# A change to a kernel

A Trainium2 kernel in raw Bass. Each change is traced through the code before it is run; then its result is given, and at the end why.

## The inputs

From the reference program:

~~~python
kernel_name = 'mk_vit_tower_cls_d1_tok_img1024_r4_167cc9'
~~~

The reference program's inputs, by name, type and shape:

~~~text
x: float32 [32, 3, 96, 96]
cls_tok: float32 [1, 1, 256]
L0_tok_W: float32 [768, 256]
L0_tok_b: float32 [256]
L0_tok_cls_token: float32 [1, 1, 256]
L0_tok_pos_emb: float32 [37, 256]
L0_attn_qkv_w: float32 [768, 256]
L0_attn_qkv_b: float32 [768]
L0_attn_o_w: float32 [256, 256]
L0_attn_o_b: float32 [256]
L0_attn_q_norm_w: float32 [16]
L0_attn_q_norm_b: float32 [16]
L0_attn_k_norm_w: float32 [16]
L0_attn_k_norm_b: float32 [16]
L0_ffn_w_gate: int32 [768, 256]
L0_ffn_w_up: int32 [768, 256]
L0_ffn_w_down: int32 [256, 768]
~~~

## The kernel

This version passes the check below. Parts that the changes do not touch are left out, as marked.

~~~python
from contextlib import ExitStack
import concourse.bass as bass
from concourse import mybir
from concourse.alu_op_type import AluOpType as ALU
ACT = mybir.ActivationFunctionType
F32 = mybir.dt.float32
F16 = mybir.dt.float16
I32 = mybir.dt.int32
AX = mybir.AxisListType
P = 128
BANK = 512
IMAGES, CH, SIDE, PATCH = 32, 3, 96, 16
GRID = SIDE // PATCH
EMB = 256
KE = EMB // P
TOK = GRID * GRID + 2
FEAT = CH * PATCH * PATCH
KF = FEAT // P
HALF = PATCH // 2
GI = 3
GT = GI * TOK
NG = -(-IMAGES // GI)
LAST_ROWS = (IMAGES - GI * (NG - 1)) * TOK
XIMG = 16
XROWS = XIMG * GRID
XTILES = IMAGES // XIMG
HEADS, HD = 16, 16
QKV = 3 * EMB
HG = 2
HR = P // HG // HD
PAIR = 2 * TOK
NPAIR = HEADS // 2
HID = 768
MT = HID // P
CG = 2
NCH = -(-NG // CG)
LN_EPS = 1e-5
RSQRT_MAGIC = float(0x5F3759DF)
NEWTON_TURNS = 3
FFN_SLOT = 3
NEWTON_OPS = 3 * NEWTON_TURNS + 1
QUANT = 1.0 / 127.0
XSCALE = 2.0 ** 11
HSCALE = 2.0 ** -3
# ... lines 45 to 47 left out
        self.buf = c % 2
        self.turn = i + c // 2
        self.real = not isinstance(self.n, int) or 0 <= self.n < NG
# ... lines 51 to 54 left out
        self.real = not known or 0 <= self.n < NCH
        self.groups = min(CG, NG - CG * self.n) if known else CG
def positive(n):
    return not isinstance(n, int) or n > 0
def vit_kernel(nc, x, cls_tok, w_emb, b_emb, cls_token, pos_emb, qkv_w, qkv_b, o_w, o_b,
               qn_w, qn_b, kn_w, kn_b, w_gate, w_up, w_down, out):
    with ExitStack() as ctx:
        def sb(name, shape, dt=F32):
            return ctx.enter_context(nc.sbuf_tensor(name, shape, dt))
        def sem(name):
            return ctx.enter_context(nc.semaphore(name))
        ident = sb("ident", [P, P])
        ident16 = sb("ident16", [P, P], F16)
        xrow = sb("xrow", [P, XTILES, CH, PATCH, GRID, PATCH])
        xcut = sb("xcut", [P, CH, 2, GRID, HALF * PATCH])
        xpt = sb("xpt", [P, KF, (NG + 1) * GI, TOK])
        xs = sb("xs", [P, 2, KF, GT])
# ... lines 72 to 74 left out
        wo_raw = sb("wo_raw", [P, KE, EMB])
        wo = sb("wo", [P, KE, EMB])
        wmean = sb("wmean", [P, KE, 2 * HEADS])
        bqkv = sb("bqkv", [P, QKV])
        bmean = sb("bmean", [P, 2 * HEADS])
        bo = sb("bo", [P, EMB])
        tok_pos = sb("tok_pos", [P, EMB])
        tok_add = sb("tok_add", [P, EMB])
        lnp = sb("lnp", [P, 4])
        par = sb("par", [P, HR])
        klnw = sb("klnw", [P, HR])
        klnb = sb("klnb", [P, HR])
        mhalf = sb("mhalf", [P, 1])
# ... lines 88 to 119 left out
        wraw = xrow.rearrange("p t c a w b -> p t (c a w b)")[:, 0].bitcast(I32).rearrange("p (n e) -> p n e", n=3)
        w16 = sb("w16", [P, 3, MT * EMB], F16)
# ... lines 122 to 129 left out
        def bank(name):
            return ctx.enter_context(nc.psum_tensor(name, [P, BANK], F32))
        score_ps = ctx.enter_context(nc.psum_tensor("score_ps", [P, HG, BANK], F32))
        spare_ps = ctx.enter_context(nc.psum_tensor("spare_ps", [P, 2, BANK], F32))
        gu_ps, acc_ps = spare_ps[:, 0], spare_ps[:, 1]
        ptq_ps0, ptq_ps1, out_ps, emb_ps = bank("ptq_ps0"), bank("ptq_ps1"), bank("out_ps"), bank("emb_ps")
        x_banks = [score_ps[:, 0], score_ps[:, 1], spare_ps[:, 0], spare_ps[:, 1]]
        x_loaded = [sem(f"x_loaded{t}") for t in range(XTILES)]
        wemb_loaded, wqkv_loaded, wo_loaded = sem("wemb_loaded"), sem("wqkv_loaded"), sem("wo_loaded")
        ffn_loaded = [sem(f"ffn_loaded{i}") for i in range(3)]
        rows_loaded, cols_loaded = sem("rows_loaded"), sem("cols_loaded")
        ident_zero, ident_ready, ident16_ready = sem("ident_zero"), sem("ident_ready"), sem("ident16_ready")
        rows_zeroed, xpt_zeroed, qm_zeroed = sem("rows_zeroed"), sem("xpt_zeroed"), sem("qm_zeroed")
        consts_ready, par_ready, tok_added, qkv_w_centred = sem("consts_ready"), sem("par_ready"), sem("tok_added"), sem("qkv_w_centred")
        means_done, bmeans_done, kln_ready = sem("means_done"), sem("bmeans_done"), sem("kln_ready")
        xcut_ready = sem("xcut_ready")
        xt_done, xt_evac_act, xt_evac_dve = sem("xt_done"), sem("xt_evac_act"), sem("xt_evac_dve")
        wt_done, wt_evac = sem("wt_done"), sem("wt_evac")
        xs_loaded = [sem(f"xs_loaded{b}") for b in range(2)]
        v_moved = [sem(f"v_moved{b}") for b in range(2)]
        emb_done, x1t_done, qkv_done = sem("emb_done"), sem("x1t_done"), sem("qkv_done")
        qkt_done, scores_done, pt_done = sem("qkt_done"), sem("scores_done"), sem("pt_done")
        v2_free, o_done, x2t_done = sem("v2_free"), sem("o_done"), sem("x2t_done")
        h_ready, stats1_done, mv1_done, ve1_done = sem("h_ready"), sem("stats1_done"), sem("mv1_done"), sem("ve1_done")
        rstd1_done, xn1_done = sem("rstd1_done"), sem("xn1_done")
# ... lines 155 to 163 left out
        w16_ready, fwt_done, fwt_evac = sem("w16_ready"), sem("fwt_done"), sem("fwt_evac")
# ... lines 165 to 168 left out
        FW_SETS = MT * KE
        FW_BATCH = 4
        QKT_EVACS = 1 + HR
        XT_WP = 3
        XT_BATCHES = KF * (GRID // XT_WP)
        W_BATCHES = (QKV // P) * KE // 4 + KE * KE // 4
        AHEAD, BEHIND = 2, 2
        steady = (NG - AHEAD - FFN_SLOT) // 2
        def x_bank(n):
            return x_banks[n % 4] if n < XT_BATCHES else x_banks[2 + n % 2]
        def slots(eng, run_slot, before_slot):
            for s in range(-AHEAD, FFN_SLOT):
                before_slot.get(s, lambda: None)()
                run_slot(0, s)
            with eng.Fori(0, steady) as i:
                run_slot(i, FFN_SLOT)
                run_slot(i, FFN_SLOT + 1)
            for s in range(FFN_SLOT + 2 * steady, FFN_SLOT + 2 * NCH):
                run_slot(0, s)
        def x_turned(n):
            return x_bank(n)[:, 0:XT_WP * XROWS].rearrange("p (wp b hp) -> p wp b hp", wp=XT_WP, b=XIMG)
        def x_patches(n):
            t, f, w0 = n // XT_BATCHES, n % XT_BATCHES // (GRID // XT_WP), n % (GRID // XT_WP) * XT_WP
            tokens = xpt[:, f, t * XIMG:(t + 1) * XIMG, 2:TOK]
            return tokens.rearrange("p b (hp wp) -> p wp b hp", wp=GRID)[:, w0:w0 + XT_WP]
        block = ctx.enter_context(nc.Block())
        @block.sync
        def _(sp):
            x_dram = x.rearrange("b c (hp p1) w -> b hp c (p1 w)", p1=PATCH)
            xrow_flat = xrow.rearrange("p t c a w b -> p t c (a w b)")
            def load_x(t):
                for c in range(CH):
                    sp.dma_start(xrow_flat[0:XROWS, t, c], x_dram[t * XIMG:(t + 1) * XIMG, :, c]).then_inc(x_loaded[t], 16)
            load_x(0)
            sp.dma_start(wqkv_raw[:], qkv_w.rearrange("(t p) k -> p t k", p=P)).then_inc(wqkv_loaded, 16)
            sp.dma_start(wo_raw[:], o_w.rearrange("(t p) k -> p t k", p=P)).then_inc(wo_loaded, 16)
            w_dram = w_emb.rearrange("(h p c) e -> p h (c e)", h=2, p=P)
            for hh in range(2):
                sp.dma_start(wemb[:, :, hh, :], w_dram[:, hh].rearrange("p (c e) -> p c e", c=CH)).then_inc(wemb_loaded, 16)
            for n, v in enumerate((qn_w, qn_b, kn_w, kn_b)):
                sp.dma_start(lnp[:, n:n + 1], v.partition_broadcast(P // HD).rearrange("r (d a) -> r d a", a=1)).then_inc(cols_loaded, 16)
            load_x(1)
            sp.wait_ge(xcut_ready, KF)
            for n, w in enumerate((w_gate, w_up)):
                sp.dma_start(wraw[:, n].rearrange("p (t k) -> p t k", t=MT), w.rearrange("(t p) k -> p t k", p=P)).then_inc(ffn_loaded[n], 16)
            sp.dma_start(wraw[:, 2].rearrange("p (t k) -> p t k", t=KE), w_down.rearrange("(t p) k -> p t k", p=P)).then_inc(ffn_loaded[2], 16)
            def move_v(g):
                if not g.real:
                    return
                count = g.n + 1
                sp.wait_ge(v_ready, count)
                sp.wait_ge(v2_free, count)
                for im in range(GI):
                    for hp in range(2):
                        sp.dma_start(v2[hp * TOK:(hp + 1) * TOK, g.buf, im, hp * HD:(hp + 1) * HD], vt[im * TOK:(im + 1) * TOK, g.buf, hp]).then_inc(v_moved[g.buf], 16)
            def slot(i, s):
                move_v(Group(i, s + 1))
            slots(sp, slot, {})
            for c in range(NCH):
                sp.wait_ge(acc_free, c + 2)
                for g in range(c * CG, min((c + 1) * CG, NG)):
                    rows = GT if g < NG - 1 else LAST_ROWS
                    sp.dma_start(out_rows[g * GT:g * GT + rows], h2[0:rows, g]).then_inc(y_stored, 16)
            sp.wait_ge(y_stored, 16 * NG)
        @block.gpsimd
        def _(pool):
            nc.gpsimd.memset(ident[:], 0.0).then_inc(ident_zero, 1)
            pool.wait_ge(ident_zero, 1)
            nc.gpsimd.affine_select(out=ident[:], in_=ident[:], compare_op=ALU.not_equal, fill=1.0, base=0,
                                    pattern=[[-1, P]], channel_multiplier=1).then_inc(ident_ready, 1)
            nc.gpsimd.memset(tok_pos[:], 0.0).then_inc(rows_zeroed, 1)
            nc.gpsimd.memset(xpt[:, :, IMAGES:(NG + 1) * GI, :], 0.0)
            nc.gpsimd.memset(xpt[:, :, 0:IMAGES, 0:2], 0.0).then_inc(xpt_zeroed, 1)
            nc.gpsimd.memset(mhalf[:], -0.5).then_inc(consts_ready, 1)
            nc.gpsimd.memset(qm[:], 0.0).then_inc(qm_zeroed, 1)
            for b in range(2):
                nc.gpsimd.memset(v2[:, b], 0.0).then_inc(v2_free, 1)
            pool.wait_ge(rows_zeroed, 1)
            for im in range(GI):
                r = im * TOK
                pool.dma_start(tok_pos[r + 1:r + TOK], pos_emb).then_inc(rows_loaded, 16)
                pool.dma_start(tok_add[r:r + 1], cls_tok.rearrange("a b e -> (a b) e")).then_inc(rows_loaded, 16)
                pool.dma_start(tok_add[r + 1:r + 2], cls_token.rearrange("a b e -> (a b) e")).then_inc(rows_loaded, 16)
                pool.dma_start(tok_add[r + 2:r + TOK], b_emb.partition_broadcast(TOK - 2)).then_inc(rows_loaded, 16)
            pool.dma_start(bqkv[0:GT], qkv_b.partition_broadcast(GT)).then_inc(rows_loaded, 16)
            pool.dma_start(bo[0:GT], o_b.partition_broadcast(GT)).then_inc(rows_loaded, 16)
            def residual(g):
                if not g.real:
                    return
                pool.wait_ge(h_ready, g.n + 1)
                nc.gpsimd.tensor_tensor(h2[0:GT, g.n], h_emb[0:GT, g.buf], bo[0:GT], ALU.add).then_inc(res_ready, 1)
            def rstd_of_tokens(g):
                if not g.real:
                    return
                pool.wait_ge(ve1_done, g.n + 1)
                nc.gpsimd.tensor_tensor(rstd1[0:GT, g.buf:g.buf + 1], ve1[0:GT, g.buf:g.buf + 1],
                                        mhalf[0:GT], ALU.pow).then_inc(rstd1_done, 1)
            def rstd_of_residual(g):
                if not g.real:
                    return
                pool.wait_ge(ve2_done, g.n + 1)
                nc.gpsimd.tensor_tensor(rstd2[0:GT], ve2[0:GT], mhalf[0:GT], ALU.pow).then_inc(rstd2_done, 1)
            def keep_residual(g):
                if not g.real:
                    return
                pool.wait_ge(h2_ready, g.n + 1)
                nc.gpsimd.tensor_copy(h2[0:GT, g.n], hcur[0:GT]).then_inc(h2_kept, 1)
            def norm_qk(g):
# ... lines 277 to 280 left out
                nc.gpsimd.tensor_tensor(view, view, rstd_qk[0:GT, g.buf].unsqueeze(2).to_broadcast([GT, 2 * HEADS, HD]),
                                        ALU.mult).then_inc(qkn_done, 1)
            def norm_probs(g):
                if not g.real:
                    return
                pool.wait_ge(rsum_done, g.n + 1)
                view = prob[0:GT, g.buf].rearrange("p j h k -> p (j h) k")
                nc.gpsimd.tensor_tensor(view, view, rsum[0:GT, g.buf].unsqueeze(2).to_broadcast([GT, HEADS, TOK]),
                                        ALU.mult).then_inc(probs_ready, 1)
            pool.wait_ge(rows_loaded, 16 * (4 * GI + 2))
            def low_hidden(c, m):
                if not c.real:
                    return
                n, T = c.n * MT + m, c.groups * GT
                pool.wait_ge(hhi_done, n + 1)
                nc.gpsimd.tensor_tensor(hlo[:, m % 2, 0:T], hf[:, m % 2, 0:T], hhi[:, m % 2, 0:T], ALU.subtract).then_inc(hlo_done, 1)
            def slot(i, s):
                c, first = Chunk(i, s), s % 2 == 1
                rstd_of_tokens(Group(i, s + 2))
                residual(Group(i, s + 2))
                norm_qk(Group(i, s + 1))
                if first:
                    low_hidden(c, 0)
                    norm_probs(Group(i, s))
                    low_hidden(c, 1)
                    rstd_of_residual(Group(i, s - 1))
                    keep_residual(Group(i, s - 1))
                    low_hidden(c, 2)
                else:
                    low_hidden(c, 3)
                    low_hidden(c, 4)
                    norm_probs(Group(i, s))
                    low_hidden(c, 5)
                    rstd_of_residual(Group(i, s - 1))
                    keep_residual(Group(i, s - 1))
            def cast_ffn_weights():
                for w in range(3):
                    pool.wait_ge(ffn_loaded[w], 16)
                    nc.gpsimd.tensor_copy(w16[:, w], wraw[:, w]).then_inc(w16_ready, 1)
            slots(pool, slot, {1: cast_ffn_weights})
        @block.tensor
        def _(pe):
            pe.wait_ge(ident_ready, 1)
            def turn_x(t):
                n = t * XT_BATCHES
                for f in range(KF):
                    pe.wait_ge(xcut_ready, t * KF + f + 1)
                    for w0 in range(0, GRID, XT_WP):
                        used = n - 4 if t == 0 else n - 2
                        if used >= 0:
                            pe.wait_ge(xt_evac_dve if used % 2 else xt_evac_act, used // 2 + 1)
                        for w in range(XT_WP):
                            mm = pe.transpose(x_bank(n)[:, w * XROWS:(w + 1) * XROWS], xcut[0:XROWS, f // 2, f % 2, w0 + w],
                                              ident[0:XROWS, 0:XROWS])
                        mm.then_inc(xt_done, 1)
                        n += 1
            turn_x(0)
            pe.wait_ge(wqkv_loaded, 16)
            pe.wait_ge(wo_loaded, 16)
            m = 0
            for raw, tiles, step in ((wqkv_raw, QKV // P, 3), (wo_raw, KE, KE)):
                for k in range(KE):
                    for r0 in range(0, tiles, step):
                        if m >= 2:
                            pe.wait_ge(wt_evac, m - 1)
                        for r in range(step):
                            mm = pe.transpose((ptq_ps0, ptq_ps1)[m % 2][:, r * P:(r + 1) * P], raw[:, r0 + r, k * P:(k + 1) * P], ident[:])
                        mm.then_inc(wt_done, 1)
                        m += 1
            pe.wait_ge(wemb_loaded, 32)
            pe.wait_ge(qkv_w_centred, 3)
            pe.wait_ge(wt_evac, 6)
            def embed(g):
                if not g.real:
                    return
                pe.wait_ge(xs_loaded[g.buf], 16 * (g.turn + 1))
                if positive(g.n - 1):
                    pe.wait_ge(qkt_evac, QKT_EVACS * (g.n - 1))
                for f in range(KF):
                    mm = pe.matmul(emb_ps[0:GT, 0:EMB], xs[:, g.buf, f], wemb[:, f // 2, f % 2], start=(f == 0), stop=(f == KF - 1))
                mm.then_inc(emb_done, 1)
            def turn_xn1(g):
                if not g.real:
# ... lines 364 to 444 left out
            def gate_up(c, m):
                if not c.real:
                    return
                T = c.groups * GT
# ... lines 449 to 457 left out
            def down(c, m):
                if not c.real:
                    return
                pe.wait_ge(hhi_done, c.n * MT + m + 1)
                pe.wait_ge(hlo_done, c.n * MT + m + 1)
                if m == 0:
                    pe.wait_ge(acc_free, c.n + 1)
                for q in range(c.groups):
                    for part in (hhi, hlo):
                        mm = pe.matmul(acc_ps[0:GT, q * EMB:(q + 1) * EMB], part[:, m % 2, q * GT:(q + 1) * GT], wdt[:, m],
                                       start=(m == 0 and q == 0 and part is hhi), stop=(m == MT - 1 and part is hlo), skip_group_check=True)
                mm.then_inc(down_done, 1)
            def slot(i, s):
                c, first = Chunk(i, s), s % 2 == 1
                embed(Group(i, s + 2))
                if not first:
                    down(c, 1)
                    down(c, 2)
                    gate_up(c, 3)
                turn_probs(Group(i, s - 1))
                turn_xn2(Group(i, s - 2))
                scores(Group(i, s))
                if first:
                    gate_up(c, 0)
                else:
                    down(c, 3)
                    gate_up(c, 4)
                turn_xn1(Group(i, s + 2))
                attend(Group(i, s - 1))
                if not first:
                    gate_up(c, 5)
                turn_qk(Group(i, s + 1))
                project_qkv(Group(i, s + 2))
                if first:
                    gate_up(c, 1)
                    down(c, 0)
                else:
                    down(c, 4)
                    down(c, 5)
                project_out(Group(i, s - 1))
                if first:
                    gate_up(c, 2)
            def turn_ffn_weights():
                pe.wait_ge(ident16_ready, 1)
                pe.wait_ge(w16_ready, 3)
                for b in range(3 * FW_SETS // FW_BATCH):
                    if b == 0:
                        pe.wait_ge(xt_evac_act, XTILES * XT_BATCHES // 2)
                        pe.wait_ge(xt_evac_dve, XTILES * XT_BATCHES // 2)
                    if b >= 2:
                        pe.wait_ge(fwt_evac, b - 1)
                    for q in range(FW_BATCH):
                        w, n = divmod(b * FW_BATCH + q, FW_SETS)
                        src = w16[:, w, n * P:(n + 1) * P]
                        mm = pe.transpose(spare_ps[:, b % 2].bitcast(F16)[:, q * P:(q + 1) * P], src, ident16[:])
                    mm.then_inc(fwt_done, 1)
            slots(pe, slot, {0: lambda: turn_x(1), 1: turn_ffn_weights})
        @block.scalar
        def _(act):
            def evac_x(t):
                for n in range(t * XT_BATCHES, (t + 1) * XT_BATCHES, 2):
                    act.wait_ge(xt_done, n + 1)
                    nc.scalar.copy(x_patches(n), x_turned(n)).then_inc(xt_evac_act, 1)
            evac_x(0)
            for m in range(4):
                act.wait_ge(wt_done, m + 1)
                nc.scalar.copy(wqkv[:, m // 2, (m % 2) * 3 * P:(m % 2 + 1) * 3 * P], (ptq_ps0, ptq_ps1)[m % 2][:, 0:3 * P]).then_inc(wt_evac, 1)
            for m in range(4, 6):
                act.wait_ge(wt_done, m + 1)
                nc.scalar.copy(wo[:, m - 4], (ptq_ps0, ptq_ps1)[m % 2][:, 0:EMB]).then_inc(wt_evac, 1)
            act.wait_ge(xt_evac_act, XT_BATCHES // 2)
            act.wait_ge(xt_evac_dve, XT_BATCHES // 2)
            act.wait_ge(xpt_zeroed, 1)
            act.wait_ge(kln_ready, 1)
            act.wait_ge(qm_zeroed, 1)
            def load_xs(g):
                if not g.real:
                    return
                if positive(g.n - 1):
                    act.wait_ge(emb_done, g.n - 1)
                act.dma_start(xs[:, g.buf], xpt.rearrange("p k b t -> p k (b t)")[:, :, bass.ds(g.n * GT, GT)]).then_inc(xs_loaded[g.buf], 16)
            def evac_pt(g):
                if not g.real:
                    return
                if positive(g.n):
                    act.wait_ge(v2_free, g.n + 2)
                for b in range(2):
                    act.wait_ge(pt_done, 2 * g.n + b + 1)
                    nc.scalar.copy(pt[:, b * 4:(b + 1) * 4], (ptq_ps0, ptq_ps1)[b][0:PAIR, 0:4 * GT].rearrange("p (c t) -> p c t", c=4)).then_inc(pt_evac, 1)
            def exponentials(g):
                if not g.real:
# ... lines 549 to 588 left out
            def tanh_gate(c, m):
                if not c.real:
                    return
                T = c.groups * GT
                act.wait_ge(gu_done, c.n * MT + m + 1)
                nc.scalar.activation(th[:, m % 2, 0:T], gu_ps[:, 0:T], ACT.Tanh, scale=0.5 * QUANT / XSCALE).then_inc(tanh_done, 1)
            def high_hidden(c, m):
                if not c.real:
                    return
                T = c.groups * GT
                act.wait_ge(gu_free, c.n * MT + m + 2)
                nc.scalar.copy(hhi[:, m % 2, 0:T], hf[:, m % 2, 0:T]).then_inc(hhi_done, 1)
            def slot(i, s):
                c, first = Chunk(i, s), s % 2 == 1
                load_xs(Group(i, s + 3))
                if not first:
                    tanh_gate(c, 3)
                evac_pt(Group(i, s - 1))
                high_x2(Group(i, s - 2))
                if not first:
                    high_hidden(c, 3)
                evac_x1t(Group(i, s + 2))
                tanh_gate(c, 0 if first else 4)
                exponentials(Group(i, s))
                high_hidden(c, 0 if first else 4)
                evac_ot(Group(i, s - 1))
                if not first:
                    tanh_gate(c, 5)
                evac_qkt(Group(i, s + 1))
                if not first:
                    high_hidden(c, 5)
                squares(Group(i, s + 2))
                if first:
                    tanh_gate(c, 1)
                    high_hidden(c, 1)
                    tanh_gate(c, 2)
                    high_hidden(c, 2)
            def evac_later_x():
                evac_x(1)
                act.wait_ge(xt_evac_act, XTILES * XT_BATCHES // 2)
                act.wait_ge(xt_evac_dve, XTILES * XT_BATCHES // 2)
            def evac_ffn_weights():
                batches = 3 * FW_SETS // FW_BATCH
                for b in range(batches):
                    done = {batches - 2: acc_free, batches - 1: gu_free}.get(b, fwt_evac)
                    act.wait_ge(fwt_done, b + 1)
                    w, n = divmod(b * FW_BATCH, FW_SETS)
                    src = spare_ps[:, b % 2].bitcast(F16)[:, 0:FW_BATCH * P]
                    if w < 2:
                        dst = (wgt, wut)[w].rearrange("p k (m c) -> p m k c", c=P)[:, n // KE:(n + FW_BATCH) // KE]
                        nc.scalar.copy(dst, src.rearrange("p (m k c) -> p m k c", k=KE, c=P)).then_inc(done, 1)
                    else:
                        for q in range(FW_BATCH):
                            k, m = divmod(n + q, MT)
                            cp = nc.scalar.copy(wdt[:, m, k * P:(k + 1) * P], src[:, q * P:(q + 1) * P])
                        cp.then_inc(done, 1)
            load_xs(Group(0, 0))
            slots(act, slot, {0: evac_later_x, 1: evac_ffn_weights})
            act.wait_ge(xs_loaded[NG % 2], 16 * (NG // 2 + 1))
        @block.vector
        def _(dve):
            dve.wait_ge(ident_ready, 1)
            nc.vector.tensor_copy(ident16[:], ident[:]).then_inc(ident16_ready, 1)
            for p in range(HR):
                cols = ident.rearrange("p (j q d) -> p j q d", q=HR, d=HD)[:, :, p]
                nc.vector.tensor_reduce(par[:, p:p + 1], cols, AX.XY, ALU.add).then_inc(par_ready, 1)
            def cut_and_evac_x(t):
                dve.wait_ge(x_loaded[t], 16 * CH)
                for f in range(KF):
                    if t > 0:
                        dve.wait_ge(xt_done, XT_BATCHES * (t - 1) + 2 * (f + 1))
                    nc.vector.tensor_copy(xcut[0:XROWS, f // 2, f % 2].rearrange("p w (a b) -> p a w b", b=PATCH),
                                          xrow[0:XROWS, t, f // 2, (f % 2) * HALF:(f % 2 + 1) * HALF]).then_inc(xcut_ready, 1)
                for n in range(t * XT_BATCHES + 1, (t + 1) * XT_BATCHES, 2):
                    dve.wait_ge(xt_done, n + 1)
                    nc.vector.tensor_copy(x_patches(n), x_turned(n)).then_inc(xt_evac_dve, 1)
            cut_and_evac_x(0)
            dve.wait_ge(wt_evac, 4)
            for k in range(KE):
                nc.vector.tensor_reduce(wmean[:, k], wqkv[:, k, 0:2 * EMB].rearrange("p (h d) -> p h d", d=HD), AX.X, ALU.add).then_inc(means_done, 1)
            for k in range(KE):
                view = wqkv[:, k, 0:2 * EMB].rearrange("p (h d) -> p h d", d=HD)
                dve.wait_ge(means_done, KE + k)
                nc.vector.tensor_scalar(wmean[:, k], wmean[:, k], 1.0 / HD, None, ALU.mult).then_inc(means_done, 1)
                dve.wait_ge(means_done, KE + k + 1)
                nc.vector.tensor_tensor(view, view, wmean[:, k].unsqueeze(2).to_broadcast([P, 2 * HEADS, HD]), ALU.subtract).then_inc(qkv_w_centred, 1)
            dve.wait_ge(rows_loaded, 16 * (4 * GI + 2))
            bview = bqkv[0:GT, 0:2 * EMB].rearrange("p (h d) -> p h d", d=HD)
            nc.vector.tensor_reduce(bmean[0:GT], bview, AX.X, ALU.add).then_inc(bmeans_done, 1)
            nc.vector.tensor_tensor(tok_add[0:GT], tok_add[0:GT], tok_pos[0:GT], ALU.add).then_inc(tok_added, 1)
            dve.wait_ge(bmeans_done, 1)
            nc.vector.tensor_scalar(bmean[0:GT], bmean[0:GT], 1.0 / HD, None, ALU.mult).then_inc(bmeans_done, 1)
            dve.wait_ge(bmeans_done, 2)
            nc.vector.tensor_tensor(bview, bview, bmean[0:GT].unsqueeze(2).to_broadcast([GT, 2 * HEADS, HD]), ALU.subtract).then_inc(qkv_w_centred, 1)
            dve.wait_ge(cols_loaded, 16 * 4)
            dve.wait_ge(par_ready, HR)
            nc.vector.tensor_scalar(klnw[:], par[:], lnp[:, 2:3], None, ALU.mult)
            nc.vector.tensor_scalar(klnb[:], par[:], lnp[:, 3:4], None, ALU.mult).then_inc(kln_ready, 1)
            dve.wait_ge(tok_added, 1)
            dve.wait_ge(qkv_w_centred, 3)
            def shift_scores(g):
                if not g.real:
                    return
                view = score_ps[0:GT, :, 0:KE * HR * TOK].rearrange("p j (h k) -> p j h k", k=TOK)
                dve.wait_ge(scores_done, g.n + 1)
                nc.vector.tensor_reduce(smax[0:GT, g.buf].rearrange("p (j h) -> p j h", j=HG), view, AX.X, ALU.max).then_inc(max_done, 1)
                dve.wait_ge(max_done, g.n + 1)
                if positive(g.n - 1):
# ... lines 697 to 800 left out
            def hidden(c, m):
                if not c.real:
                    return
                n, T = c.n * MT + m, c.groups * GT
                dve.wait_ge(tanh_done, n + 1)
                nc.vector.scalar_tensor_tensor(out=gated[:, m % 2, 0:T], in0=th[:, m % 2, 0:T], scalar=1.0, in1=gu_ps[:, 0:T],
                                               op0=ALU.add, op1=ALU.mult).then_inc(gated_done, 1)
                dve.wait_ge(gated_done, n + 1)
                nc.vector.scalar_tensor_tensor(out=hf[:, m % 2, 0:T], in0=gu_ps[:, T:2 * T], scalar=0.5 * (QUANT / XSCALE) ** 2 * HSCALE,
                                               in1=gated[:, m % 2, 0:T], op0=ALU.mult, op1=ALU.mult).then_inc(gu_free, 1)
# ... lines 811 to 820 left out
            def slot(i, s):
                embedded, attended = Group(i, s + 2), Group(i, s - 1)
                c, first = Chunk(i, s), s % 2 == 1
                embed_tokens(embedded)
                if embedded.real:
                    dve.wait_ge(stats1_done, embedded.n + 1)
                newton_turn(Group(i, s + 1), 1)
                token_variance(embedded)
                newton_turn(Group(i, s + 1), 2)
                norm_tokens(embedded)
                if not first:
                    hidden(c, 3)
                low_x2(Group(i, s - 2))
                shift_scores(Group(i, s))
                hidden(c, 0 if first else 4)
                sum_probs(Group(i, s))
                if not first:
                    hidden(c, 5)
                bias_qkv(embedded)
                if first:
                    hidden(c, 1)
                add_attention(attended)
                if attended.real:
                    dve.wait_ge(stats2_done, attended.n + 1)
                sum_squares(embedded)
                residual_variance(attended)
                if first:
                    hidden(c, 2)
                variance_qk(embedded)
                guess_rstd(embedded)
                norm_residual(attended)
                newton_turn(embedded, 0)
                if not first:
                    add_ffn(c)
            slots(dve, slot, {0: lambda: cut_and_evac_x(1)})
_INS = ["x", "cls_tok", "L0_tok_W", "L0_tok_b", "L0_tok_cls_token", "L0_tok_pos_emb", "L0_attn_qkv_w", "L0_attn_qkv_b",
        "L0_attn_o_w", "L0_attn_o_b", "L0_attn_q_norm_w", "L0_attn_q_norm_b", "L0_attn_k_norm_w", "L0_attn_k_norm_b",
        "L0_ffn_w_gate", "L0_ffn_w_up", "L0_ffn_w_down"]
def kernel(**inputs):
# ... lines 860 to 864 left out
    for name in _INS:
        a = _np.ascontiguousarray(inputs[name])
        arrays[f"in_{name}"] = a
        args.append(nc.dram_tensor(f"in_{name}", a.shape, mybir.dt.from_np(a.dtype), kind="ExternalInput").ap())
    args.append(nc.dram_tensor("out_0", (IMAGES, TOK, EMB), F32, kind="ExternalOutput").ap())
# ... lines 870 to 873 left out
~~~

## The check

Each version is built for the chip and then run in the instruction-level simulator with its race detector on. The run must end, and the outputs must be finite and agree with the reference within bounds. A version can fail by a data race, a semaphore race, a deadlock, NaN or inf, wrong values, a read of memory that it has not written, or a refusal by the build. The simulator fills memory that was never written with NaN and refuses most reads of bytes that still belong to an earlier tile.

## Change 1, to the kernel above

~~~diff
--- before.py
+++ after.py
@@ -14,6 +14,7 @@
 EMB = 256
 KE = EMB // P
 TOK = GRID * GRID + 2
+TABLE = TOK + 2
 FEAT = CH * PATCH * PATCH
 KF = FEAT // P
 HALF = PATCH // 2
@@ -78,7 +79,8 @@
         bqkv = sb("bqkv", [P, QKV])
         bmean = sb("bmean", [P, 2 * HEADS])
         bo = sb("bo", [P, EMB])
-        tok_pos = sb("tok_pos", [P, EMB])
+        row_table = sb("row_table", [TABLE, EMB])
+        row_sel = sb("row_sel", [TABLE, GT])
         tok_add = sb("tok_add", [P, EMB])
         lnp = sb("lnp", [P, 4])
         par = sb("par", [P, HR])
@@ -134,15 +136,16 @@
         gu_ps, acc_ps = spare_ps[:, 0], spare_ps[:, 1]
         ptq_ps0, ptq_ps1, out_ps, emb_ps = bank("ptq_ps0"), bank("ptq_ps1"), bank("out_ps"), bank("emb_ps")
         x_banks = [score_ps[:, 0], score_ps[:, 1], spare_ps[:, 0], spare_ps[:, 1]]
-        x_loaded = [sem(f"x_loaded{t}") for t in range(XTILES)]
+        x_loaded = [[sem(f"x_loaded{t}_{c}") for c in range(CH)] for t in range(XTILES)]
         wemb_loaded, wqkv_loaded, wo_loaded = sem("wemb_loaded"), sem("wqkv_loaded"), sem("wo_loaded")
         ffn_loaded = [sem(f"ffn_loaded{i}") for i in range(3)]
         rows_loaded, cols_loaded = sem("rows_loaded"), sem("cols_loaded")
         ident_zero, ident_ready, ident16_ready = sem("ident_zero"), sem("ident_ready"), sem("ident16_ready")
-        rows_zeroed, xpt_zeroed, qm_zeroed = sem("rows_zeroed"), sem("xpt_zeroed"), sem("qm_zeroed")
-        consts_ready, par_ready, tok_added, qkv_w_centred = sem("consts_ready"), sem("par_ready"), sem("tok_added"), sem("qkv_w_centred")
+        table_loaded, sel_zero, sel_ready, tok_turned = sem("table_loaded"), sem("sel_zero"), sem("sel_ready"), sem("tok_turned")
+        xpt_zeroed, qm_zeroed = sem("xpt_zeroed"), sem("qm_zeroed")
+        par_ready, tok_added, qkv_w_centred = sem("par_ready"), sem("tok_added"), sem("qkv_w_centred")
         means_done, bmeans_done, kln_ready = sem("means_done"), sem("bmeans_done"), sem("kln_ready")
-        xcut_ready = sem("xcut_ready")
+        xcut_ready = [sem(f"xcut_ready{t}") for t in range(XTILES)]
         xt_done, xt_evac_act, xt_evac_dve = sem("xt_done"), sem("xt_evac_act"), sem("xt_evac_dve")
         wt_done, wt_evac = sem("wt_done"), sem("wt_evac")
         xs_loaded = [sem(f"xs_loaded{b}") for b in range(2)]
@@ -176,15 +179,20 @@
         steady = (NG - AHEAD - FFN_SLOT) // 2
         def x_bank(n):
             return x_banks[n % 4] if n < XT_BATCHES else x_banks[2 + n % 2]
-        def slots(eng, run_slot, before_slot):
+        def slots(eng, run_slot):
             for s in range(-AHEAD, FFN_SLOT):
-                before_slot.get(s, lambda: None)()
                 run_slot(0, s)
             with eng.Fori(0, steady) as i:
                 run_slot(i, FFN_SLOT)
                 run_slot(i, FFN_SLOT + 1)
             for s in range(FFN_SLOT + 2 * steady, FFN_SLOT + 2 * NCH):
                 run_slot(0, s)
+        def x_bank_free(eng, n):
+            used = n - 4 if n < XT_BATCHES else n - 2
+            if used >= XT_BATCHES:
+                eng.wait_ge(xt_evac_act, used + 1 - XT_BATCHES // 2)
+            elif used >= 0:
+                eng.wait_ge(xt_evac_dve if used % 2 else xt_evac_act, used // 2 + 1)
         def x_turned(n):
             return x_bank(n)[:, 0:XT_WP * XROWS].rearrange("p (wp b hp) -> p wp b hp", wp=XT_WP, b=XIMG)
         def x_patches(n):
@@ -198,17 +206,23 @@
             xrow_flat = xrow.rearrange("p t c a w b -> p t c (a w b)")
             def load_x(t):
                 for c in range(CH):
-                    sp.dma_start(xrow_flat[0:XROWS, t, c], x_dram[t * XIMG:(t + 1) * XIMG, :, c]).then_inc(x_loaded[t], 16)
+                    sp.dma_start(xrow_flat[0:XROWS, t, c], x_dram[t * XIMG:(t + 1) * XIMG, :, c]).then_inc(x_loaded[t][c], 16)
             load_x(0)
             sp.dma_start(wqkv_raw[:], qkv_w.rearrange("(t p) k -> p t k", p=P)).then_inc(wqkv_loaded, 16)
-            sp.dma_start(wo_raw[:], o_w.rearrange("(t p) k -> p t k", p=P)).then_inc(wo_loaded, 16)
             w_dram = w_emb.rearrange("(h p c) e -> p h (c e)", h=2, p=P)
             for hh in range(2):
                 sp.dma_start(wemb[:, :, hh, :], w_dram[:, hh].rearrange("p (c e) -> p c e", c=CH)).then_inc(wemb_loaded, 16)
+            sp.dma_start(row_table[0:1], cls_tok.rearrange("a b e -> (a b) e")).then_inc(table_loaded, 16)
+            sp.dma_start(row_table[1:TOK], pos_emb).then_inc(table_loaded, 16)
+            sp.dma_start(row_table[TOK:TOK + 1], cls_token.rearrange("a b e -> (a b) e")).then_inc(table_loaded, 16)
+            sp.dma_start(row_table[TOK + 1:TABLE], b_emb.rearrange("(a e) -> a e", a=1)).then_inc(table_loaded, 16)
+            sp.dma_start(wo_raw[:], o_w.rearrange("(t p) k -> p t k", p=P)).then_inc(wo_loaded, 16)
+            load_x(1)
+            sp.dma_start(bqkv[0:GT], qkv_b.partition_broadcast(GT)).then_inc(rows_loaded, 16)
+            sp.dma_start(bo[0:GT], o_b.partition_broadcast(GT)).then_inc(rows_loaded, 16)
             for n, v in enumerate((qn_w, qn_b, kn_w, kn_b)):
                 sp.dma_start(lnp[:, n:n + 1], v.partition_broadcast(P // HD).rearrange("r (d a) -> r d a", a=1)).then_inc(cols_loaded, 16)
-            load_x(1)
-            sp.wait_ge(xcut_ready, KF)
+            sp.wait_ge(xcut_ready[0], KF)
             for n, w in enumerate((w_gate, w_up)):
                 sp.dma_start(wraw[:, n].rearrange("p (t k) -> p t k", t=MT), w.rearrange("(t p) k -> p t k", p=P)).then_inc(ffn_loaded[n], 16)
             sp.dma_start(wraw[:, 2].rearrange("p (t k) -> p t k", t=KE), w_down.rearrange("(t p) k -> p t k", p=P)).then_inc(ffn_loaded[2], 16)
@@ -223,7 +237,7 @@
                         sp.dma_start(v2[hp * TOK:(hp + 1) * TOK, g.buf, im, hp * HD:(hp + 1) * HD], vt[im * TOK:(im + 1) * TOK, g.buf, hp]).then_inc(v_moved[g.buf], 16)
             def slot(i, s):
                 move_v(Group(i, s + 1))
-            slots(sp, slot, {})
+            slots(sp, slot)
             for c in range(NCH):
                 sp.wait_ge(acc_free, c + 2)
                 for g in range(c * CG, min((c + 1) * CG, NG)):
@@ -236,22 +250,30 @@
             pool.wait_ge(ident_zero, 1)
             nc.gpsimd.affine_select(out=ident[:], in_=ident[:], compare_op=ALU.not_equal, fill=1.0, base=0,
                                     pattern=[[-1, P]], channel_multiplier=1).then_inc(ident_ready, 1)
-            nc.gpsimd.memset(tok_pos[:], 0.0).then_inc(rows_zeroed, 1)
+            nc.gpsimd.memset(row_sel[:], 0.0).then_inc(sel_zero, 1)
+            images = [[0, GI], [1, TOK]]
+            pool.wait_ge(sel_zero, 1)
+            nc.gpsimd.affine_select(out=row_sel[:], in_=row_sel[:], compare_op=ALU.not_equal, fill=1.0, base=0,
+                                    pattern=images, channel_multiplier=-1).then_inc(sel_zero, 1)
+            pool.wait_ge(sel_zero, 2)
+            nc.gpsimd.affine_select(out=row_sel[:], in_=row_sel[:], compare_op=ALU.not_equal, fill=1.0, base=-1 - P * TOK,
+                                    pattern=images, channel_multiplier=P).then_inc(sel_zero, 1)
+            pool.wait_ge(sel_zero, 3)
+            nc.gpsimd.affine_select(out=row_sel[:], in_=row_sel[:], compare_op=ALU.is_gt, fill=1.0, base=2 + P * (TOK + 1),
+                                    pattern=[[0, GI], [-1, TOK]], channel_multiplier=-P).then_inc(sel_ready, 1)
             nc.gpsimd.memset(xpt[:, :, IMAGES:(NG + 1) * GI, :], 0.0)
             nc.gpsimd.memset(xpt[:, :, 0:IMAGES, 0:2], 0.0).then_inc(xpt_zeroed, 1)
-            nc.gpsimd.memset(mhalf[:], -0.5).then_inc(consts_ready, 1)
+            nc.gpsimd.memset(mhalf[:], -0.5)
             nc.gpsimd.memset(qm[:], 0.0).then_inc(qm_zeroed, 1)
             for b in range(2):
                 nc.gpsimd.memset(v2[:, b], 0.0).then_inc(v2_free, 1)
-            pool.wait_ge(rows_zeroed, 1)
-            for im in range(GI):
-                r = im * TOK
-                pool.dma_start(tok_pos[r + 1:r + TOK], pos_emb).then_inc(rows_loaded, 16)
-                pool.dma_start(tok_add[r:r + 1], cls_tok.rearrange("a b e -> (a b) e")).then_inc(rows_loaded, 16)
-                pool.dma_start(tok_add[r + 1:r + 2], cls_token.rearrange("a b e -> (a b) e")).then_inc(rows_loaded, 16)
-                pool.dma_start(tok_add[r + 2:r + TOK], b_emb.partition_broadcast(TOK - 2)).then_inc(rows_loaded, 16)
-            pool.dma_start(bqkv[0:GT], qkv_b.partition_broadcast(GT)).then_inc(rows_loaded, 16)
-            pool.dma_start(bo[0:GT], o_b.partition_broadcast(GT)).then_inc(rows_loaded, 16)
+            for t in range(1, XTILES):
+                for f in range(KF):
+                    pool.wait_ge(x_loaded[t][f // 2], 16)
+                    pool.wait_ge(xt_done, XT_BATCHES * (t - 1) + 2 * (f + 1))
+                    nc.gpsimd.tensor_copy(xcut[0:XROWS, f // 2, f % 2].rearrange("p w (a b) -> p a w b", b=PATCH),
+                                          xrow[0:XROWS, t, f // 2, (f % 2) * HALF:(f % 2 + 1) * HALF]).then_inc(xcut_ready[t], 1)
+            pool.wait_ge(rows_loaded, 16 * 2)
             def residual(g):
                 if not g.real:
                     return
@@ -287,7 +309,6 @@
                 view = prob[0:GT, g.buf].rearrange("p j h k -> p (j h) k")
                 nc.gpsimd.tensor_tensor(view, view, rsum[0:GT, g.buf].unsqueeze(2).to_broadcast([GT, HEADS, TOK]),
                                         ALU.mult).then_inc(probs_ready, 1)
-            pool.wait_ge(rows_loaded, 16 * (4 * GI + 2))
             def low_hidden(c, m):
                 if not c.real:
                     return
@@ -313,28 +334,26 @@
                     low_hidden(c, 5)
                     rstd_of_residual(Group(i, s - 1))
                     keep_residual(Group(i, s - 1))
-            def cast_ffn_weights():
-                for w in range(3):
-                    pool.wait_ge(ffn_loaded[w], 16)
-                    nc.gpsimd.tensor_copy(w16[:, w], wraw[:, w]).then_inc(w16_ready, 1)
-            slots(pool, slot, {1: cast_ffn_weights})
+            pool.wait_ge(ffn_loaded[0], 16)
+            nc.gpsimd.tensor_copy(w16[:, 0], wraw[:, 0]).then_inc(w16_ready, 1)
+            slots(pool, slot)
         @block.tensor
         def _(pe):
             pe.wait_ge(ident_ready, 1)
-            def turn_x(t):
-                n = t * XT_BATCHES
-                for f in range(KF):
-                    pe.wait_ge(xcut_ready, t * KF + f + 1)
+            def turn_x(t, features):
+                for f in features:
+                    pe.wait_ge(xcut_ready[t], f + 1)
                     for w0 in range(0, GRID, XT_WP):
-                        used = n - 4 if t == 0 else n - 2
-                        if used >= 0:
-                            pe.wait_ge(xt_evac_dve if used % 2 else xt_evac_act, used // 2 + 1)
+                        n = t * XT_BATCHES + f * (GRID // XT_WP) + w0 // XT_WP
+                        x_bank_free(pe, n)
                         for w in range(XT_WP):
                             mm = pe.transpose(x_bank(n)[:, w * XROWS:(w + 1) * XROWS], xcut[0:XROWS, f // 2, f % 2, w0 + w],
                                               ident[0:XROWS, 0:XROWS])
                         mm.then_inc(xt_done, 1)
-                        n += 1
-            turn_x(0)
+            turn_x(0, range(KF))
+            pe.wait_ge(table_loaded, 16 * 4)
+            pe.wait_ge(sel_ready, 1)
+            pe.matmul(out_ps[0:GT, 0:EMB], row_sel[:], row_table[:], start=True, stop=True).then_inc(tok_turned, 1)
             pe.wait_ge(wqkv_loaded, 16)
             pe.wait_ge(wo_loaded, 16)
             m = 0
@@ -348,8 +367,6 @@
                         mm.then_inc(wt_done, 1)
                         m += 1
             pe.wait_ge(wemb_loaded, 32)
-            pe.wait_ge(qkv_w_centred, 3)
-            pe.wait_ge(wt_evac, 6)
             def embed(g):
                 if not g.real:
                     return
@@ -470,6 +487,14 @@
             def slot(i, s):
                 c, first = Chunk(i, s), s % 2 == 1
                 embed(Group(i, s + 2))
+                if s == -2:
+                    turn_x(1, range(KF // 2))
+                    pe.wait_ge(wt_evac, 6)
+                    pe.wait_ge(qkv_w_centred, KE)
+                if s == -1:
+                    turn_x(1, range(KF // 2, KF))
+                if s == 0:
+                    turn_ffn_weights()
                 if not first:
                     down(c, 1)
                     down(c, 2)
@@ -502,8 +527,7 @@
                 pe.wait_ge(w16_ready, 3)
                 for b in range(3 * FW_SETS // FW_BATCH):
                     if b == 0:
-                        pe.wait_ge(xt_evac_act, XTILES * XT_BATCHES // 2)
-                        pe.wait_ge(xt_evac_dve, XTILES * XT_BATCHES // 2)
+                        pe.wait_ge(xt_evac_act, (XTILES - 1) * XT_BATCHES + XT_BATCHES // 2)
                     if b >= 2:
                         pe.wait_ge(fwt_evac, b - 1)
                     for q in range(FW_BATCH):
@@ -511,31 +535,30 @@
                         src = w16[:, w, n * P:(n + 1) * P]
                         mm = pe.transpose(spare_ps[:, b % 2].bitcast(F16)[:, q * P:(q + 1) * P], src, ident16[:])
                     mm.then_inc(fwt_done, 1)
-            slots(pe, slot, {0: lambda: turn_x(1), 1: turn_ffn_weights})
+            slots(pe, slot)
         @block.scalar
         def _(act):
-            def evac_x(t):
-                for n in range(t * XT_BATCHES, (t + 1) * XT_BATCHES, 2):
+            def evac_x(batches):
+                for n in batches:
                     act.wait_ge(xt_done, n + 1)
                     nc.scalar.copy(x_patches(n), x_turned(n)).then_inc(xt_evac_act, 1)
-            evac_x(0)
+            def load_xs(g):
+                if not g.real:
+                    return
+                if positive(g.n - 1):
+                    act.wait_ge(emb_done, g.n - 1)
+                act.dma_start(xs[:, g.buf], xpt.rearrange("p k b t -> p k (b t)")[:, :, bass.ds(g.n * GT, GT)]).then_inc(xs_loaded[g.buf], 16)
+            evac_x(range(0, XT_BATCHES, 2))
+            act.wait_ge(xt_evac_act, XT_BATCHES // 2)
+            act.wait_ge(xt_evac_dve, XT_BATCHES // 2)
+            act.wait_ge(xpt_zeroed, 1)
+            load_xs(Group(0, 0))
             for m in range(4):
                 act.wait_ge(wt_done, m + 1)
                 nc.scalar.copy(wqkv[:, m // 2, (m % 2) * 3 * P:(m % 2 + 1) * 3 * P], (ptq_ps0, ptq_ps1)[m % 2][:, 0:3 * P]).then_inc(wt_evac, 1)
             for m in range(4, 6):
                 act.wait_ge(wt_done, m + 1)
                 nc.scalar.copy(wo[:, m - 4], (ptq_ps0, ptq_ps1)[m % 2][:, 0:EMB]).then_inc(wt_evac, 1)
-            act.wait_ge(xt_evac_act, XT_BATCHES // 2)
-            act.wait_ge(xt_evac_dve, XT_BATCHES // 2)
-            act.wait_ge(xpt_zeroed, 1)
-            act.wait_ge(kln_ready, 1)
-            act.wait_ge(qm_zeroed, 1)
-            def load_xs(g):
-                if not g.real:
-                    return
-                if positive(g.n - 1):
-                    act.wait_ge(emb_done, g.n - 1)
-                act.dma_start(xs[:, g.buf], xpt.rearrange("p k b t -> p k (b t)")[:, :, bass.ds(g.n * GT, GT)]).then_inc(xs_loaded[g.buf], 16)
             def evac_pt(g):
                 if not g.real:
                     return
@@ -600,7 +623,19 @@
                 nc.scalar.copy(hhi[:, m % 2, 0:T], hf[:, m % 2, 0:T]).then_inc(hhi_done, 1)
             def slot(i, s):
                 c, first = Chunk(i, s), s % 2 == 1
+                if s == 1:
+                    act.wait_ge(xt_evac_act, XTILES * XT_BATCHES - XT_BATCHES // 2)
                 load_xs(Group(i, s + 3))
+                if s in (-2, -1):
+                    first_batch = XT_BATCHES + (s + AHEAD) * XT_BATCHES // 2
+                    evac_x(range(first_batch, first_batch + XT_BATCHES // 2))
+                if s == -1:
+                    act.wait_ge(ffn_loaded[1], 16)
+                    nc.scalar.copy(w16[:, 1], wraw[:, 1]).then_inc(w16_ready, 1)
+                    act.wait_ge(kln_ready, 1)
+                    act.wait_ge(qm_zeroed, 1)
+                if s == 0:
+                    evac_ffn_weights()
                 if not first:
                     tanh_gate(c, 3)
                 evac_pt(Group(i, s - 1))
@@ -623,10 +658,6 @@
                     high_hidden(c, 1)
                     tanh_gate(c, 2)
                     high_hidden(c, 2)
-            def evac_later_x():
-                evac_x(1)
-                act.wait_ge(xt_evac_act, XTILES * XT_BATCHES // 2)
-                act.wait_ge(xt_evac_dve, XTILES * XT_BATCHES // 2)
             def evac_ffn_weights():
                 batches = 3 * FW_SETS // FW_BATCH
                 for b in range(batches):
@@ -642,8 +673,7 @@
                             k, m = divmod(n + q, MT)
                             cp = nc.scalar.copy(wdt[:, m, k * P:(k + 1) * P], src[:, q * P:(q + 1) * P])
                         cp.then_inc(done, 1)
-            load_xs(Group(0, 0))
-            slots(act, slot, {0: evac_later_x, 1: evac_ffn_weights})
+            slots(act, slot)
             act.wait_ge(xs_loaded[NG % 2], 16 * (NG // 2 + 1))
         @block.vector
         def _(dve):
@@ -652,17 +682,16 @@
             for p in range(HR):
                 cols = ident.rearrange("p (j q d) -> p j q d", q=HR, d=HD)[:, :, p]
                 nc.vector.tensor_reduce(par[:, p:p + 1], cols, AX.XY, ALU.add).then_inc(par_ready, 1)
-            def cut_and_evac_x(t):
-                dve.wait_ge(x_loaded[t], 16 * CH)
-                for f in range(KF):
-                    if t > 0:
-                        dve.wait_ge(xt_done, XT_BATCHES * (t - 1) + 2 * (f + 1))
-                    nc.vector.tensor_copy(xcut[0:XROWS, f // 2, f % 2].rearrange("p w (a b) -> p a w b", b=PATCH),
-                                          xrow[0:XROWS, t, f // 2, (f % 2) * HALF:(f % 2 + 1) * HALF]).then_inc(xcut_ready, 1)
-                for n in range(t * XT_BATCHES + 1, (t + 1) * XT_BATCHES, 2):
-                    dve.wait_ge(xt_done, n + 1)
-                    nc.vector.tensor_copy(x_patches(n), x_turned(n)).then_inc(xt_evac_dve, 1)
-            cut_and_evac_x(0)
+            for f in range(KF):
+                if f % 2 == 0:
+                    dve.wait_ge(x_loaded[0][f // 2], 16)
+                nc.vector.tensor_copy(xcut[0:XROWS, f // 2, f % 2].rearrange("p w (a b) -> p a w b", b=PATCH),
+                                      xrow[0:XROWS, 0, f // 2, (f % 2) * HALF:(f % 2 + 1) * HALF]).then_inc(xcut_ready[0], 1)
+            for n in range(1, XT_BATCHES, 2):
+                dve.wait_ge(xt_done, n + 1)
+                nc.vector.tensor_copy(x_patches(n), x_turned(n)).then_inc(xt_evac_dve, 1)
+            dve.wait_ge(tok_turned, 1)
+            nc.vector.tensor_copy(tok_add[0:GT], out_ps[0:GT, 0:EMB]).then_inc(tok_added, 1)
             dve.wait_ge(wt_evac, 4)
             for k in range(KE):
                 nc.vector.tensor_reduce(wmean[:, k], wqkv[:, k, 0:2 * EMB].rearrange("p (h d) -> p h d", d=HD), AX.X, ALU.add).then_inc(means_done, 1)
@@ -672,20 +701,20 @@
                 nc.vector.tensor_scalar(wmean[:, k], wmean[:, k], 1.0 / HD, None, ALU.mult).then_inc(means_done, 1)
                 dve.wait_ge(means_done, KE + k + 1)
                 nc.vector.tensor_tensor(view, view, wmean[:, k].unsqueeze(2).to_broadcast([P, 2 * HEADS, HD]), ALU.subtract).then_inc(qkv_w_centred, 1)
-            dve.wait_ge(rows_loaded, 16 * (4 * GI + 2))
-            bview = bqkv[0:GT, 0:2 * EMB].rearrange("p (h d) -> p h d", d=HD)
-            nc.vector.tensor_reduce(bmean[0:GT], bview, AX.X, ALU.add).then_inc(bmeans_done, 1)
-            nc.vector.tensor_tensor(tok_add[0:GT], tok_add[0:GT], tok_pos[0:GT], ALU.add).then_inc(tok_added, 1)
-            dve.wait_ge(bmeans_done, 1)
-            nc.vector.tensor_scalar(bmean[0:GT], bmean[0:GT], 1.0 / HD, None, ALU.mult).then_inc(bmeans_done, 1)
-            dve.wait_ge(bmeans_done, 2)
-            nc.vector.tensor_tensor(bview, bview, bmean[0:GT].unsqueeze(2).to_broadcast([GT, 2 * HEADS, HD]), ALU.subtract).then_inc(qkv_w_centred, 1)
-            dve.wait_ge(cols_loaded, 16 * 4)
-            dve.wait_ge(par_ready, HR)
-            nc.vector.tensor_scalar(klnw[:], par[:], lnp[:, 2:3], None, ALU.mult)
-            nc.vector.tensor_scalar(klnb[:], par[:], lnp[:, 3:4], None, ALU.mult).then_inc(kln_ready, 1)
             dve.wait_ge(tok_added, 1)
-            dve.wait_ge(qkv_w_centred, 3)
+            def centre_bias():
+                dve.wait_ge(rows_loaded, 16 * 2)
+                bview = bqkv[0:GT, 0:2 * EMB].rearrange("p (h d) -> p h d", d=HD)
+                nc.vector.tensor_reduce(bmean[0:GT], bview, AX.X, ALU.add).then_inc(bmeans_done, 1)
+                dve.wait_ge(cols_loaded, 16 * 4)
+                dve.wait_ge(par_ready, HR)
+                nc.vector.tensor_scalar(klnw[:], par[:], lnp[:, 2:3], None, ALU.mult)
+                nc.vector.tensor_scalar(klnb[:], par[:], lnp[:, 3:4], None, ALU.mult).then_inc(kln_ready, 1)
+                dve.wait_ge(bmeans_done, 1)
+                nc.vector.tensor_scalar(bmean[0:GT], bmean[0:GT], 1.0 / HD, None, ALU.mult).then_inc(bmeans_done, 1)
+                dve.wait_ge(bmeans_done, 2)
+                nc.vector.tensor_tensor(bview, bview, bmean[0:GT].unsqueeze(2).to_broadcast([GT, 2 * HEADS, HD]), ALU.subtract).then_inc(qkv_w_centred, 1)
+                dve.wait_ge(qkv_w_centred, KE + 1)
             def shift_scores(g):
                 if not g.real:
                     return
@@ -836,6 +865,11 @@
                 sum_probs(Group(i, s))
                 if not first:
                     hidden(c, 5)
+                if s == -2:
+                    centre_bias()
+                if s == -1:
+                    dve.wait_ge(ffn_loaded[2], 16)
+                    nc.vector.tensor_copy(w16[:, 2], wraw[:, 2]).then_inc(w16_ready, 1)
                 bias_qkv(embedded)
                 if first:
                     hidden(c, 1)
@@ -852,7 +886,7 @@
                 newton_turn(embedded, 0)
                 if not first:
                     add_ffn(c)
-            slots(dve, slot, {0: lambda: cut_and_evac_x(1)})
+            slots(dve, slot)
 _INS = ["x", "cls_tok", "L0_tok_W", "L0_tok_b", "L0_tok_cls_token", "L0_tok_pos_emb", "L0_attn_qkv_w", "L0_attn_qkv_b",
         "L0_attn_o_w", "L0_attn_o_b", "L0_attn_q_norm_w", "L0_attn_q_norm_b", "L0_attn_k_norm_w", "L0_attn_k_norm_b",
         "L0_ffn_w_gate", "L0_ffn_w_up", "L0_ffn_w_down"]
~~~

### Trace

1. Hunks in order.
- Constants and buffers: TABLE = 40. `tok_pos` becomes `row_table` [40, 256] and `row_sel` [40, 114], 456 bytes more per partition.
- Semaphores: `x_loaded` per tile and channel, `xcut_ready` per tile, new `table_loaded`, `sel_zero`, `sel_ready`, `tok_turned`; `rows_zeroed` and `consts_ready` go.
- `slots` loses its hooks; `x_bank_free` is new.
- SP: four table loads, `bqkv` and `bo` loads, new order.
- Pool: three selects build `row_sel`; Pool cuts x tile 1; it casts only `w16[:, 0]`.
- PE: a table matmul into `out_ps`; `turn_x(1)` split over slots -2 and -1; `turn_ffn_weights` inside slot 0; weight waits moved into slot -2.
- ACT: `load_xs(Group(0, 0))` earlier, all of tile 1 evacuated here, `w16[:, 1]` cast, `kln_ready` and `qm_zeroed` waits moved to slot -1.
- DVE: `tok_add` copied from PSUM, `centre_bias` in slot -2, `w16[:, 2]` cast in slot -1.

2. Does `row_sel` select the right rows? TOK = 38. Select 1 tests t - p != 0, so 1.0 lands at p = t. Select 2 tests 128p + t - 1 - 4864, zero only at p = 38, t = 1. Select 3 keeps where 4994 - 128p - t > 0. At p = 39 that is 2 - t, so t = 0, 1 are kept and t >= 2 filled; at p = 38 the value is at least 93. Token 0 is row 0 (`cls_tok`). Token 1 is `pos_emb[0]` plus row 38 (`cls_token`). Tokens from 2 are their position row plus row 39 (`b_emb`). This equals the old sum. `sel_zero` reaches 1, 2, 3 with a wait at each step.

3. Is the table matmul fed and legal? Rows 0, 1..37, 38, 39 are filled by four DMAs; `pe.wait_ge(table_loaded, 16 * 4)` is the full sum. K = 40, M = 114, N = 256 fp32 is 1 KiB, inside one bank. DVE reads after `tok_turned`, and copies to `tok_add`, then waits `tok_added`. Could PE overwrite `out_ps` too soon? The bodies of `attend` and `project_out` are left out, but their first real calls are slot 1, for group 0. They lie behind `norm_probs`, which waits for `rsum_done` from DVE, later than the copy on that queue.

4. The x banks. XT_BATCHES = 12. For n = 0..11 the rule is unchanged: n - 4, even to ACT, odd to DVE. n = 12 uses bank 2, last used by 10: ACT >= 6. n = 13 uses bank 3, last used by 11: DVE >= 6. n = 14: used 12, ACT >= 12 + 1 - 6 = 7, and batch 12 is ACT's seventh copy. n = 23: used 21, ACT >= 16, the copy of batch 21. ACT copies 12..17 in slot -2 and 18..23 in slot -1; PE turns f = 0..2 and 3..5 there, the same batches. The total is 18, matching slot 1's wait of 24 - 6 and the PE wait of 12 + 6. Score banks 0 and 1 last hold batches 8 and 9, covered by the n = 12 and 13 waits.

5. `xcut` tile 1 on Pool. f waits `x_loaded[1][f // 2]` and `xt_done` >= 2(f + 1), so PE has finished reading that f of tile 0. PE then waits `xcut_ready[1]` >= f + 1. `wraw` lies over `xrow[:, 0]`; SP waits `xcut_ready[0]` = 6, raised only by DVE after all three channel loads. Both operands are SBUF, legal for Pool.

6. Are tokens present before `load_xs` reads them? Groups 0 to 4 need images 0..14, all tile 0, after ACT 6, DVE 6 and `xpt_zeroed`. Group 5 (images 15..17) is loaded in slot 2, behind slot 1's wait for 18. That wait is ACT's own completion count, so DMA issue is ordered.

7. Can the moved waits form a cycle? PE before slot -2 needs `load_xs(0)`, which ACT now issues before the weight copies, and those need only `wt_done`. PE slot -2 waits `qkv_w_centred` 2, raised by DVE before its slots. ACT slot -1 waits `kln_ready`, raised in DVE slot -2, whose `norm_tokens` needs Pool's `rstd1`. Pool first needs `x_loaded[1]`, `xt_done` 12, `rows_loaded` 32 and `ffn_loaded[0]`; SP issues the loads, blocked only by `xcut_ready[0]`, and PE raises `xt_done` in its turn of tile 0. `w16_ready` 3 needs Pool before its slots plus ACT and DVE in slot -1; PE asks in slot 0. The graph goes forward only.

8. FFN weights. 9 batches; b = 8 waits `fwt_evac` 7, from b = 0..6. b = 7 raises `acc_free`, b = 8 `gu_free`, as before. Three engines raise `w16_ready`, but the only wait is for the whole total, so no subset meets it. int32 to fp16 copies read and write SBUF on ACT and DVE.

9. Weights and bias. `wo` and `wqkv` are first used by PE after `wt_evac` 6 and `qkv_w_centred` 2 in slot -2. `centre_bias` waits `rows_loaded` 32 and ends on `qkv_w_centred` 3, ahead of `bias_qkv(0)`. `qm` and `klnw` should first be needed by `evac_qkt`, real from slot -1; its body is left out.

10. `mhalf` loses `consts_ready`, which no printed line awaited. Is its first read, in `rstd_of_tokens(0)`, ordered? Earlier ACT waited `qm_zeroed` before `load_xs(0)`, so the memset lay behind `ve1_done`. Now that chain reaches back only to `xpt_zeroed`, one instruction before the memset. What remains is Pool's own order. Writer and reader are the same engine on the same partitions. The Trainium skill's GPSIMD page says core k serves its own 16 partitions and starts the next instruction after its share of the last; the hazard it describes is a read of another core's partitions. This is not that case, and the `qm` and `v2` memsets, six cuts and a cast lie between. The hardware order holds; a detector demanding a semaphore for it cannot be shown from the printed lines, although the self-waits on `sel_zero` make it conceivable.

11. Weighing. Selection, counts, banks and queue order all close. The riskiest new access is Pool's read of `mhalf`, closed by same-core order rather than a semaphore; a race report there is the main alternative. The forecast is a pass, with that reservation.

Verdict before the run: it passes the check (chance of passing: 66 in 100).

### Result

The version failed with a data race.

~~~text
RaceCondition: Single-core race (core 0)
READ(mhalf) without proper synchronization with prior op WRITE(mhalf) which is Pool instruction #14, but this READ is only synchronized with Pool instructions through #13.
Prior Instruction I-185 :  PL Memset out=[dt.float32@mhalf_set:[[1, 128], [1, 1]]] mode=Const constant=3204448256 
Current Instruction I-211 :  PL TensorTensor wait:S[ve1_done]>=1 out=[dt.float32@rstd1_set:[[2, 114], [1, 1]]] in=[dt.float32@ve1_set:[[2, 114], [1, 1]], dt.float32@mhalf_set:[[1, 114], [1, 1]]] op=AluOpType.pow  update:S[rstd1_done]++1
~~~

## Trying a fix

Step 10 found this: the WRITE is Pool #14, the `mhalf` memset; the READ, `rstd_of_tokens(0)` after `ve1_done` >= 1, is ordered only through #13, the memset raising `xpt_zeroed`. Restoring `consts_ready` and making Pool wait on it directly supplies the completion edge for both `mhalf` readers.

~~~diff
--- before.py
+++ after.py
@@ -144,5 +144,5 @@
         table_loaded, sel_zero, sel_ready, tok_turned = sem("table_loaded"), sem("sel_zero"), sem("sel_ready"), sem("tok_turned")
         xpt_zeroed, qm_zeroed = sem("xpt_zeroed"), sem("qm_zeroed")
-        par_ready, tok_added, qkv_w_centred = sem("par_ready"), sem("tok_added"), sem("qkv_w_centred")
+        consts_ready, par_ready, tok_added, qkv_w_centred = sem("consts_ready"), sem("par_ready"), sem("tok_added"), sem("qkv_w_centred")
         means_done, bmeans_done, kln_ready = sem("means_done"), sem("bmeans_done"), sem("kln_ready")
         xcut_ready = [sem(f"xcut_ready{t}") for t in range(XTILES)]
@@ -264,5 +264,5 @@
             nc.gpsimd.memset(xpt[:, :, IMAGES:(NG + 1) * GI, :], 0.0)
             nc.gpsimd.memset(xpt[:, :, 0:IMAGES, 0:2], 0.0).then_inc(xpt_zeroed, 1)
-            nc.gpsimd.memset(mhalf[:], -0.5)
+            nc.gpsimd.memset(mhalf[:], -0.5).then_inc(consts_ready, 1)
             nc.gpsimd.memset(qm[:], 0.0).then_inc(qm_zeroed, 1)
             for b in range(2):
@@ -274,4 +274,5 @@
                     nc.gpsimd.tensor_copy(xcut[0:XROWS, f // 2, f % 2].rearrange("p w (a b) -> p a w b", b=PATCH),
                                           xrow[0:XROWS, t, f // 2, (f % 2) * HALF:(f % 2 + 1) * HALF]).then_inc(xcut_ready[t], 1)
+            pool.wait_ge(consts_ready, 1)
             pool.wait_ge(rows_loaded, 16 * 2)
             def residual(g):
~~~

The memset alone raises `consts_ready` to 1, and Pool waits for that before any slot, so both `pow` reads of `mhalf` follow the completed write. The wait depends only on an earlier Pool instruction and cannot form a cycle. One semaphore more is needed, as before the change. The main remaining risk is a second race in the moved startup work, hidden because the run stopped at the first report; the printed counts show none. Chance of passing: 84 in 100.

The patched version passed the check.

The run confirms that with `consts_ready` raised by the memset and awaited before Pool's slots, the check finds no race and no second fault; the patched version was not run on a chip. The patch supplies the missing semaphore order and keeps all the moves of the change, giving up only Pool's freedom to pass that point before the memset completes. By the printed evidence it only quiets the check: each Pool core reads `mhalf` in partitions that it wrote itself, with or without the patch.

## Why change 1 failed

The deciding rule comes from the message: with no drain between them, a Pool read needs a semaphore chain that reaches the Pool write; issue order alone does not count. In the passing kernel that chain was incidental. ACT waited for `qm_zeroed`, raised by the memset after `mhalf`, ahead of `load_xs(Group(0, 0))`; no printed line awaited `consts_ready` itself.

On a chip, writer and reader both start at partition 0, so each core reads partitions that it wrote itself. The GPSIMD page describes the hazard for partitions that a different core wrote. The printed evidence points to the checker alone objecting; no chip run shows it.

The trace in hindsight. Step 10 found the exact pair and the lost chain, then closed it with "The hardware order holds". It did not settle whether the race detector would credit Pool's own order on the same partitions. The printed code spoke against that: the kernel waits on `sel_zero`, `ident_zero` and, on DVE, `means_done` between dependent instructions of one engine, and the passing kernel's `mhalf` read was covered by a semaphore chain. The step noted the `sel_zero` waits and left a report as "conceivable", and step 11 ranked the race as the main alternative while forecasting a pass.

The step also leaned on distance, "the `qm` and `v2` memsets, six cuts and a cast lie between"; intervening instructions without a wait that covers the memset order nothing for the checker. The cuts' waits are on `x_loaded` and `xt_done`, and the later ones on `rows_loaded` and `ffn_loaded[0]`, none of them downstream of the `mhalf` memset. Step 7 also misplaces one dependency: PE needs `load_xs(Group(0, 0))` inside slot -2, at `embed`, and not before that slot; this adds no cycle. The other counts, 7, 16 and 18 for ACT and the selects, recount correctly.

To carry over. When a change drops an increment or moves a wait to a later point, recompute which instruction each remaining semaphore chain reaches: with no drain between, a Pool write one instruction past that point is unordered for the race detector, even against a later read on Pool itself.
